# A change to a kernel

A Trainium2 kernel in raw Bass. Each change is traced through the code before it is run; then its result is given, and at the end why.

## The inputs

From the reference program:

~~~python
kernel_name = 'mk_prb_d4_jaxref_r8_d00b11'
~~~

The reference program's inputs, by name, type and shape:

~~~text
L0_attn_x: float32 [1, 1024, 256]
L0_attn_Wqd: float32 [256, 64]
L0_attn_Wqu: float32 [64, 256]
L0_attn_Wqr: float32 [64, 1024]
L0_attn_Wkvd: float32 [256, 64]
L0_attn_Wku: float32 [64, 256]
L0_attn_Wvu: float32 [64, 256]
L0_attn_Wkr: float32 [256, 64]
L0_attn_Wo: float32 [256, 256]
L0_ffn_W_gate: float32 [16, 256]
L0_ffn_W_qkv: float32 [768, 256]
L1_attn_Ws: float32 [256, 32]
L1_attn_Wa: float32 [256, 32]
L1_attn_Wo: float32 [256, 256]
L1_attn_bo: float32 [256]
L1_ffn_SU_ug: float32 [256]
L1_ffn_SU_dp: float32 [1024]
L1_ffn_Wscale_ug: float32 [2048]
L1_ffn_Wscale_dp: float32 [256]
L1_ffn_W_up: float32 [1024, 256]
L1_ffn_W_gate: float32 [1024, 256]
L1_ffn_W_down: float32 [256, 1024]
L2_attn_w_qkv: float32 [768, 256]
L2_attn_w_out: float32 [256, 256]
L2_ffn_gate_w: float32 [8, 256]
L2_ffn_w_gate: float32 [8, 128, 256]
L2_ffn_w_up: float32 [8, 128, 256]
L2_ffn_w_down: float32 [8, 256, 128]
L2_ffn_sh_gate: float32 [256, 256]
L2_ffn_sh_up: float32 [256, 256]
L2_ffn_sh_down: float32 [256, 256]
L2_ffn_se_gate_w: float32 [1, 256]
L3_attn_Wq: float32 [256, 256]
L3_attn_bq: float32 [256]
L3_attn_Wk: float32 [256, 256]
L3_attn_bk: float32 [256]
L3_attn_Wv: float32 [256, 256]
L3_attn_bv: float32 [256]
L3_attn_Wg: float32 [256, 256]
L3_attn_bg: float32 [256]
L3_ffn_w1: float32 [704, 256]
L3_ffn_w2: float32 [704, 256]
L3_ffn_w3: float32 [256, 704]
~~~

## The kernel

This version passes the check below. Parts that the changes do not touch are left out, as marked.

~~~python
from contextlib import ExitStack
import numpy as np
import concourse.bass as bass
from concourse import mybir
F32, F32R, BF16 = mybir.dt.float32, mybir.dt.float32r, mybir.dt.bfloat16
ALU = mybir.AluOpType
ACT = mybir.ActivationFunctionType
AX = mybir.AxisListType.X
P = 128
T, D = 1024, 256
NT, DC = T // P, D // P
HALF = 512
H, HD, RD, LAT = 16, 16, 64, 64
GH = 4
NG = H // GH
HV, VW = HD + 1, 32
RANK = 32
INTER, E, F3 = 1024, 8, 704
FC = INTER // P
# ... lines 20 to 24 left out
STACK = len(Q_PARTS) * HD
MLA = RD + HD
MLA_ONE = RD + 3 * HD
# ... lines 28 to 31 left out
        for part in range(1 + (j >= NT // 2)):
# ... lines 33 to 70 left out
READ, EXPONENTIAL = (368, 2.5), (400, 2)
MASKED, HANDOVER, SHORT = 1900, 480, 600
class Pace:
# ... lines 74 to 78 left out
    def unit(self, columns, width, reads=1):
# ... lines 80 to 88 left out
def points_of(groups, i, kt):
    heads = GH if kt < NT // 2 else GH // 2
# ... lines 91 to 152 left out
    through, n = {}, 0
    for name, count in names:
        n += count
        through[name] = n
    return through
def build(nc, ins, out):
    with ExitStack() as ctx:
# ... lines 160 to 164 left out
        def over(base, name, shape, at=0):
            return nc.alloc_sbuf_tensor_at(name, shape, F32R, offset=offset[base] + 4 * at)
        def sem(name):
            return ctx.enter_context(nc.semaphore(name))
# ... lines 169 to 177 left out
        Kg = sb("Kg", [P, T], BF16)
# ... lines 179 to 181 left out
        OT = sb("OT", [P, T])
        WA = sb("WA", [P, 7186])
        WB = sb("WB", [P, 4352])
        identf = sb("identf", [P, P])
# ... lines 186 to 206 left out
        head = sb("head", [P, GH])
# ... lines 208 to 230 left out
        psA = ctx.enter_context(nc.psum_tensor("psA", [P, 2, 2 * HALF], F32))
# ... lines 232 to 243 left out
        part = carve(WA)
# ... lines 245 to 250 left out
        part = carve(WA)
        w_qkv2, w_o2 = part(DC, 3 * D), part(DC, D)
# ... lines 253 to 257 left out
        part = carve(WB)
        w_up, w_dn, ws_dp = part(DC, INTER), part(FC, D), part(D)
        part = carve(Ks[:, 4 * T:])
        w_gt, h256, w_o1, w_sa = part(DC, INTER), part(DC, D), part(DC, D), part(DC, 2 * RANK)
        bo1 = part(D)
        part = carve(WB)
        w31, w32, w33 = part(DC, F3), part(DC, F3), part(F3C, D)
        part = carve(W3q)
# ... lines 266 to 269 left out
        lat = OT
# ... lines 271 to 277 left out
        def slot(t, n, rows=P, base=0):
            return t[base:base + rows, n * T:(n + 1) * T]
        def split_place(u):
            if u < 2:
                b = (Pr[:, 6 * T:6 * T + 3 * HALF], WA[:, w_qkv0_at:w_qkv0_at + 3 * HALF])[u]
                return (slot(Pr, 2), xnT[:, 1, :])[u], b.bitcast(BF16).rearrange("p (s t) -> p s t", s=3)
            if u == 6:
                flat = gate[:].rearrange("p c t -> p (c t)")
                return OT[:], flat[:, 0:3 * HALF].bitcast(BF16).rearrange("p (s t) -> p s t", s=3)
# ... lines 287 to 292 stand in the diff
            if p < 2:
                return slot(Pr, p), slot(Pr, 4 + p)
            return slot(WB, p % 2), slot(WB, 2) if p % 2 == 0 else slot(Qs, 7) if p == 3 else xnT[:, 0, :]
        key_stack = WA[:, 6784:6784 + NT * (STACK + 2) // 2].bitcast(BF16).rearrange("p (j s) -> p j s", j=NT)
        def masked_keys(h):
            return fT[:].rearrange("p c t -> p (c t)").bitcast(BF16)[:, h * T:(h + 1) * T]
        def tile_cols(j):
            return slice(j * P, (j + 1) * P)
        def gate_filled(m):
            return A["gate2 first"] - 1 + m if m < 2 else A["oT2"] + m - 1
# ... lines 303 to 306 left out
        def piece_sources(m):
            c = tile_cols(m % E)
# ... lines 309 to 315 left out
        d_q2 = dram("d_q2", (3, D, T), BF16)
        d_k2 = dram("d_k2", (3, D, T), BF16)
# ... lines 318 to 355 left out
        A = numbered(
# ... lines 357 to 419 left out
        consts_in, w0_in, w1_in, w2_in, w3_in, moe_in, w1b_in, w3m_in = (
            sem(n) for n in ("consts_in", "w0_in", "w1_in", "w2_in", "w3_in", "moe_in", "w1b_in", "w3m_in"))
        a_filled, a_drained, d_filled, d_drained = (
            sem(n) for n in ("a_filled", "a_drained", "d_filled", "d_drained"))
# ... lines 424 to 433 left out
        ident_in, w0b_in = sem("ident_in"), sem("w0b_in")
# ... lines 435 to 444 left out
        split_done, late_split_done = sem("split_done"), sem("late_split_done")
        split_stored = [sem(f"split_stored{n}") for n in range(3)]
        mla_in, rest_in = ([sem(f"{s}{n}") for n in range(2)] for s in ("mla_in", "rest_in"))
# ... lines 448 to 453 stand in the diff
        se_args, se_ready, comb_ready, comb_out = (
            sem(n) for n in ("se_args", "se_ready", "comb_ready", "comb_out"))
        comb_in = [sem(f"comb_in{e}") for e in range(E)]
# ... lines 457 to 464 left out
        N_CONSTS, N_W0, N_W0B, N_W1, N_W1B, N_W2, N_W3, N_W3M, N_MOE = 7, 7, 3, 4, 5, 7, 5, 4, 1
        block = ctx.enter_context(nc.Block())
        @block.sync
        def _(sp):
            def load(dst, src, s):
                sp.dma_start(dst, src).then_inc(s, 16)
# ... lines 471 to 490 left out
            def nope_store(u, part):
                load((d_qn, d_kn)[u // 2][part, tile_cols(u % 2), :], nope_place(u)[part], nope_stored)
            def rope_store(p, part):
                load(d_qr[part, tile_cols(p), :], rope_place(p)[1 - part], rope_stored)
# ... lines 495 to 499 left out
            halves = [slice(half * HALF, (half + 1) * HALF) for half in range(2)]
            nope_high = ((Qr, RD, HD, d_qn[0]), (Kr, RD, HD, d_kn[0]))
            nope_rest = ((Qr, RD + HD, HD, d_qn[0]), (Qr, RD + 2 * HD, HD, d_qn[1]),
                         (Kr, RD + HD, HD, d_kn[1]), (Kr, RD + 2 * HD, HD, d_kn[0]))
            def load_high(i, half):
                load_mla(i, halves[half], ((Qr, 0, RD, d_qr[0]), *nope_high), mla_in[half])
            def load_rest(i, half):
                load_mla(i, halves[half], (*nope_rest, (Qr2, 0, RD, d_qr[0]), (Qr2, RD, RD, d_qr[1])), rest_in[half])
            def load_stack(i):
# ... lines 509 to 518 stand in the diff
                    load(Ks[:].bitcast(BF16)[STACK:STACK + 1, o:o + GH * T], ins["c_ones4b"].bitcast(BF16), s)
            def place_nope(u, part, heads, row, s):
                t = (Qr, Kr)[u // 2]
                for h in heads:
                    load(slot(t, h, HD, row).bitcast(F32), nope_place(u)[part][h * HD:(h + 1) * HD, :], s)
            sp.wait_ge(v_cleared, 3)
            load(Kr[MLA_ONE:MLA_ONE + 1, 0:GH * T].bitcast(F32), onesf[0:GH * T // P, :], kr_in)
            sp.wait_ge(nope_cut, 1)
            place_nope(0, 0, (0, 1), RD, first_in[0])
            sp.wait_ge(nope_cut, 2)
            place_nope(2, 0, (0, 1), RD, first_in[0])
            sp.wait_ge(kr_ready, 1)
# ... lines 531 to 535 left out
            place_nope(0, 0, range(GH), RD + HD, first_rest_in)
            place_nope(2, 0, range(GH), RD + 2 * HD, first_rest_in)
            sp.wait_ge(nope_low, 1)
            place_nope(0, 1, range(GH), RD + 2 * HD, first_rest_in)
            sp.wait_ge(nope_low, 2)
            place_nope(2, 1, range(GH), RD + HD, first_rest_in)
            for p in range(2):
                sp.wait_ge(rope_low, p + 1)
                for k in range(2):
                    load(slot(Qr2, 2 * p + k, RD, RD).bitcast(F32), rope_place(p)[0][k * RD:(k + 1) * RD, :], first_rest_in)
            def store_rotated(p):
                sp.wait_ge(rope_high, p + 1)
                rope_store(p, 0)
                sp.wait_ge(rope_low, p + 1)
# ... lines 550 to 553 left out
            sp.wait_ge(split_done, 1)
            load(d_gq[:, tile_cols(0), :].rearrange("s d t -> d s t"), split_place(0)[1], split_stored[0])
            for u in (1, 3):
                sp.wait_ge(nope_low, 2 + u // 2 + 1)
                for part in range(2):
                    nope_store(u, part)
            sp.wait_ge(nope_stored, 16 * 8)
            sp.wait_ge(split_stored[0], 16)
            load_stack(1)
            for i in GROUPS[0]:
                if i == 1:
                    sp.wait_ge(split_done, 2)
                    load(d_gq[:, tile_cols(1), :].rearrange("s d t -> d s t"), split_place(1)[1], split_stored[1])
                if is_mla(i) and i < 2 * NG - 2:
                    store_rotated(i + 2)
                    store_rotated(i + 3)
                    sp.wait_ge(rope_stored, 16 * 2 * (i + 2))
                    if i == 0:
                        load_stack(3)
                    sp.wait_ge(a_filled, scored(i, NT // 2 - 1))
                    load_high(i + 2, 0)
                    sp.wait_ge(a_filled, A[f"att{i}"])
# ... lines 576 to 578 left out
                if i in (1, 3):
                    sp.wait_ge(a_filled, A[f"att{i}"])
                    sp.wait_ge(split_stored[1], 16)
# ... lines 582 to 587 left out
                if i == 2 * NG - 2:
                    sp.wait_ge(a_filled, A[f"att{i}"])
# ... lines 590 to 594 left out
            sp.wait_ge(d_drained, DU[f"o{2 * NG - 1}"])
            load(w_qkv2, tiles("Wqkv2T"), w2_in)
            load(w_o2, tiles("Wo2T"), w2_in)
            load(w_rt2, tiles("Wrt2T"), w2_in)
            load(w_eg, tiles("WegT"), w2_in)
            load(w_eu, tiles("WeuT"), w2_in)
            load(w_sg, tiles("WsgT"), w2_in)
            load(w_sd, tiles("WsdT"), w2_in)
            sp.wait_ge(d_drained, DU["mrowL1"])
            load(Q1[3 * RANK:3 * RANK + 1, :].bitcast(F32), mrow[0:NT, :], mrow_in)
            sp.wait_ge(d_drained, DU["down1"])
            load(w31, tiles("w31T"), w3_in)
            load(w32, tiles("w32T"), w3_in)
            full = F3 // P
# ... lines 609 to 621 stand in the diff
                    sp.wait_ge(split_stored[1], 16 * 2)
                    load_stack(GROUPS[2][0])
                if u == 2:
                    load_stack(GROUPS[2][1])
            sp.wait_ge(split_stored[0], 16 * 3)
            sp.wait_ge(split_stored[2], 16)
            sp.wait_ge(a_filled, A["v2"] + GH)
            load_stack(GROUPS[2][2])
            load_stack(GROUPS[2][3])
            sp.wait_ge(a_drained, A["cT"])
            load(d_cb, seT, comb_out)
            sp.wait_ge(comb_out, 16)
            sp.wait_ge(pv_done, NT * (LAST + 1) - 1)
            for e in range(E // 2):
                load(slot(Pr, e), d_cb[e:e + 1, :].broadcast_to([P, T]), comb_in[e])
            sp.wait_ge(pv_done, NT * (LAST + 1))
            for e in range(E // 2, E):
                load(slot(Pr, e), d_cb[e:e + 1, :].broadcast_to([P, T]), comb_in[e])
            sp.wait_ge(d_drained, DU[f"o{LAST}"])
# ... lines 641 to 643 left out
            sp.wait_ge(d_filled, DU["gsum"] + 2 * 4)
            load(w_ed, ins["WedT"].rearrange("(e p) n -> p e n", p=P), moe_in)
            for u in range(NT // 2):
                sp.wait_ge(d_drained, DU["down3"] - NT // 2 + u + 1)
                load(out.rearrange("(j p) d -> p j d", p=P)[:, 2 * u:2 * u + 2, :], x[:, 2 * u:2 * u + 2, :], stored)
            sp.wait_ge(stored, 16 * NT // 2)
        @block.gpsimd
        def _(pool):
            steps = [0]
            def link(instr):
                steps[0] += 1
                instr.then_inc(pool_step, 1)
                pool.wait_ge(pool_step, steps[0])
            def clear_values():
                link(pool.memset(Vh[:], 0.0))
                for j in range(NT):
# ... lines 660 to 670 stand in the diff
            pool.memset(onesf[:], 1.0).then_inc(v_cleared, 1)
            pool.wait_ge(w0_in, 16 * N_W0)
            h2 = RD // 2
# ... lines 674 to 680 left out
            pool.tensor_tensor(wq_low[:], WA[:, 2 * DC * P:2 * DC * P + 2 * T], wq_high[:],
                               ALU.subtract).then_inc(q_parts_ready, 1)
            pool.wait_ge(kr_ready, 1)
            pool.tensor_tensor(Kr2[0:RD, :], kr, slot(Kr, 0, RD).bitcast(F32), ALU.subtract).then_inc(kr_ready, 1)
            def rope_add(p):
                pool.wait_ge(d_drained, DU[f"rope{p}"])
                v, b = rope_place(p)
                pool.tensor_tensor(v, v, b, ALU.add).then_inc(rope_sum, 1)
            def rope_rest(p):
                pool.wait_ge(rope_high, p + 1)
                v, b = rope_place(p)
                pool.tensor_tensor(v.bitcast(F32R), v, b, ALU.subtract).then_inc(rope_low, 1)
            def nope_rest(u):
                pool.wait_ge(a_drained, A[f"nope{u}"])
                high_part, v = nope_place(u)
                pool.tensor_tensor(v.bitcast(F32R), v, high_part, ALU.subtract).then_inc(nope_low, 1)
# ... lines 697 to 701 left out
            def split_step(u, k, done=split_done):
                v, b = split_place(u)
                if k == 0:
                    link(pool.tensor_copy(b[:, 0], v))
                elif k == 1:
                    link(pool.tensor_tensor(v, v, b[:, 0], ALU.subtract))
                elif k == 2:
                    link(pool.tensor_copy(b[:, 1], v))
                else:
                    pool.tensor_tensor(b[:, 2], v, b[:, 1], ALU.subtract).then_inc(done, 1)
            def split(u, filled, done=split_done):
                pool.wait_ge(a_drained, filled)
                for k in range(4):
                    split_step(u, k, done)
# ... lines 716 to 718 left out
            def mask_exponentials(i, kt):
# ... lines 720 to 722 left out
                pool.affine_select(out=block_, in_=block_, pattern=[[0, GH], [1, P]], compare_op=ALU.is_ge, fill=0.0,
                                   base=0, channel_multiplier=-1).then_inc(masked, 1)
            STEPS_AT = (0, 4, 8, 12, 13, 14, 14, 14, 14)
            steps_1 = [(s, q, op) for s in range(3) for q in range(0, FC, 2 << s) for op in (ALU.add, ALU.subtract)]
            def butterfly(s, q, op):
# ... lines 728 to 730 left out
                done = pool.tensor_tensor(b[:, lo if op == ALU.add else hi], a[:, lo], a[:, hi], op)
# ... lines 732 to 752 left out
            def weights_low(cut, low, w, high_part):
                pool.wait_ge(cut, 1)
                for c in range(DC):
                    pool.tensor_tensor(low[:, c, :], w[:, c, :], high_part[:, c, :], ALU.subtract).then_inc(low1_ready, 1)
# ... lines 757 to 759 left out
            pool.tensor_tensor(Q1[RANK:2 * RANK, :], qk1[0:RANK, :], Q1[0:RANK, :], ALU.subtract).then_inc(q1_low, 1)
            pool.wait_ge(q1_low, 1)
            weights_low(gt_cut, gt_low, w_gt, gt_high)
            for c in range(DC):
                pool.wait_ge(xh_cut, c + 1)
                pool.tensor_tensor(xh_low[:, c, :], fT[:, c, :], xh_high[:, c, :], ALU.subtract).then_inc(xh_split, 1)
            pool.wait_ge(dn_cut, 2)
# ... lines 767 to 776 stand in the diff
                    op = pool.tensor_tensor(low, w, high_part, ALU.subtract)
                op.then_inc(piece_split, 1)
            for i in GROUPS[2]:
                for kt in range(NT):
# ... lines 781 to 791 left out
            pool.tensor_tensor(ed_low[:, 0:E // 2], w_ed[:, 0:E // 2], ed_high[0][:], ALU.subtract).then_inc(ed_split, 1)
            pool.wait_ge(w3m_cut, 1)
            pool.wait_ge(hid2_split, E)
            pool.tensor_tensor(w3m_low[:], w3m, w3m_high[:], ALU.subtract).then_inc(w3m_split, 1)
# ... lines 796 to 800 left out
        def _(act):
            n = [0]
            def take():
                n[0] += 1
                act.wait_ge(a_filled, n[0])
                return psA[:, (n[0] - 1) % 2, :]
            def copy_units(dsts):
                for dst in dsts:
                    src = take()
                    act.activation(dst, src[0:dst.shape[0], :] if len(dst.shape) == 2 else src, ACT.Copy).then_inc(a_drained, 1)
            def copy_half(dst, half):
                src = take().rearrange("p (c t) -> p c t", c=DC)
                act.activation(dst[:, :, half * HALF:(half + 1) * HALF], src, ACT.Copy).then_inc(a_drained, 1)
# ... lines 814 to 832 left out
            def attention(groups):
                for i in groups:
                    for kt in range(NT):
# ... lines 836 to 840 left out
                        if (i, kt) == (LAST, 1):
                            act.wait_ge(se_args, 1)
                            act.activation(sig3[:], lr[:, 9, 0:3 * NT].rearrange("p (j s) -> p j s", s=3), ACT.Exp,
                                           scale=-1.0).then_inc(se_ready, 1)
# ... lines 845 to 851 left out
                        if kt < NT // 2:
                            for h in range(GH):
                                src = take()
                                act.activation(place[:, h, q0:T], src[:, q0:T], ACT.Exp,
                                               scale=score_scale(i)).then_inc(a_drained, 1)
                        else:
                            for h in range(0, GH, 2):
                                src = take().rearrange("p (h t) -> p h t", h=2)
                                act.activation(place[:, h:h + 2, q0:T], src[:, :, q0 - HALF:HALF], ACT.Exp,
                                               scale=score_scale(i)).then_inc(a_drained, 1)
# ... lines 862 to 916 left out
            act.activation(lat_parts[0:LAT, :], src[0:LAT, :], ACT.Copy).then_inc(a_drained, 1)
            src = take()
            act.activation(nope_place(0)[0].bitcast(F32R), src, ACT.Copy).then_inc(nope_cut, 1)
            act.activation(nope_place(0)[1], src, ACT.Copy).then_inc(a_drained, 1)
            act.wait_ge(kr_sum, 1)
            act.activation(slot(Kr, 0, RD), kr, ACT.Copy)
            act.activation(slot(Kr, 1, RD), kr, ACT.Copy).then_inc(kr_ready, 1)
            src = take()
            act.activation(nope_place(2)[0].bitcast(F32R), src, ACT.Copy).then_inc(nope_cut, 1)
            rope_cut(0)
            act.activation(nope_place(2)[1], src, ACT.Copy).then_inc(a_drained, 1)
            rope_cut(1)
            for item in PRE0:
                if item == ("nope", 1) or item == ("nope", 3):
                    nope(item[1])
                elif item[0] == "qr2":
                    act.wait_ge(rope_placed, 2)
                    act.activation(Qr2[0:RD, :], Qr[0:RD, 0:GH * T].bitcast(F32), ACT.Copy).then_inc(qr2_ready, 1)
                elif item[0] == "gq":
                    copy_units([split_place(item[1])[0]])
                elif item[0] == "router":
                    act.activation(rt[:, 0, :], take()[:, 0:NT * H], ACT.Copy).then_inc(a_drained, 1)
# ... lines 939 to 946 left out
            act.activation(up_high[:], w_up, ACT.Copy).then_inc(up_cut, 1)
            def first_values(u):
                src = take().rearrange("p (j d) -> p j d", d=D)
                act.activation(V1[:, 4 * u:4 * u + 4, 0:D], src, ACT.Copy).then_inc(a_drained, 1)
            act.wait_ge(pv_done, NT * 2 * NG)
            act.activation(OT[:, HALF:T], psO[:, HALF:T], ACT.Copy).then_inc(o_drained, 1)
# ... lines 953 to 959 left out
            act.activation(Q1[0:RANK, :], q, ACT.Copy).then_inc(q1_ready, 1)
            act.wait_ge(k1_ready, 1)
            act.activation(Q1[2 * RANK:3 * RANK, :], q, ACT.Copy).then_inc(a_drained, 1)
            first_values(1)
            act.wait_ge(w1b_in, 16 * N_W1B)
            act.activation(gt_high[:], w_gt, ACT.Copy).then_inc(gt_cut, 1)
            act.activation(gam[:, 0:1], ln[:, 1, 0:1], ACT.Exp)
            def cut_transformed(c):
                act.wait_ge(a_drained, A["xh"] - DC + c + 1)
                act.activation(xh_high[:, c, :], fT[:, c, :], ACT.Copy).then_inc(xh_cut, 1)
            copy_units([fT[:, c, :] for c in range(DC)])
            for kt in range(NT):
                src = take()
                act.activation(slot(Pr, kt)[:, kt * P:T], src[:, kt * P:T], ACT.Exp,
                               scale=float(1.0 / np.sqrt(RANK))).then_inc(a_drained, 1)
            for c in range(DC):
                cut_transformed(c)
            def cut_hidden(m):
                act.wait_ge(d_drained, DU["pv1"] + 2 * (m + 1))
                act.activation(hid1_high[:, m, :], slot(Qs, m), ACT.Copy).then_inc(hid1_cut, 1)
            for m in range(FC):
# ... lines 981 to 983 left out
                act.activation(gate[:, m % 2, :], src, ACT.Silu,
                               scale=su[:, DC + 2 * FC + m:DC + 2 * FC + m + 1]).then_inc(a_drained, 1)
                if m >= 2:
                    cut_hidden(m - 2)
                else:
                    act.wait_ge(d_filled, DU["pv1"])
                    half = slice(m * FC // 2, (m + 1) * FC // 2)
# ... lines 991 to 1007 stand in the diff
            maxima_row(GROUPS[2][0])
            attention(GROUPS[2])
            for m in range(E + DC):
# ... lines 1011 to 1019 left out
                if DC <= m <= E:
                    act.activation(hid2_high[:, m - DC, :], slot(Qs, m - DC), ACT.Copy).then_inc(hid2_cut, 1)
                if m == E:
                    act.wait_ge(d_drained, DU["gsum"] + 2 * E)
                    act.activation(hid2_high[:, E - 1, :], slot(Qs, E - 1), ACT.Copy).then_inc(hid2_cut, 1)
                if m == E - 1:
                    act.wait_ge(moe_in, 16 * N_MOE)
                    for half in range(2):
                        act.activation(ed_high[half][:], w_ed[:, half * E // 2:(half + 1) * E // 2],
                                       ACT.Copy).then_inc(ed_cut, 1)
            act.wait_ge(w3m_in, 16 * N_W3M)
            act.wait_ge(d_filled, DU["up2"])
            act.activation(w3m_high[:], w3m, ACT.Copy).then_inc(w3m_cut, 1)
            for half, pieces in ((0, (0, 1, 2)), (1, (3,))):
                std(chosen=pieces)
                src = take().rearrange("p (c t) -> p c t", c=DC)
                act.activation(xn_high[:, :, half * HALF:(half + 1) * HALF], src, ACT.Copy).then_inc(high3_ready, 1)
# ... lines 1037 to 1043 left out
            def cut(m):
                act.wait_ge(d_drained, DU["q3"] + 2 * (m + 1))
                r = f3_rows(m)
                act.activation(slot(hid_high, HIGH_PLACES[m], r), slot(Ks, m, r), ACT.Copy).then_inc(hid_cut, 1)
# ... lines 1048 to 1058 left out
        def _(dve):
# ... lines 1060 to 1065 left out
            def link(instr):
                steps[0] += 1
                instr.then_inc(dve_step, 1)
                dve.wait_ge(dve_step, steps[0])
# ... lines 1070 to 1079 left out
            def norm(tiles=(0, NT)):
# ... lines 1081 to 1084 left out
                dve.tensor_scalar(ln[:, 0, s], mv[:, s, 1], EPS_LN, None, ALU.add).then_inc(ln_var, 1)
# ... lines 1086 to 1092 left out
                for j in js:
                    dve.tensor_scalar(xn[:, j, :], x[:, j, :], mv[:, j, 0:1], ln[:, 4, j:j + 1],
                                      ALU.subtract, ALU.mult).then_inc(xn_ready, 1)
            norms = [0]
            def rope(p):
# ... lines 1098 to 1101 left out
                elif p == 5:
                    dve.wait_ge(a_drained, A["gq1"])
                for dst, table in zip(rope_place(p), (cos, sin)):
                    for half in range(2):
                        c = slice(half * HALF, (half + 1) * HALF)
                        dve.tensor_tensor(dst[:, c], take(), table[:, c], ALU.mult).then_inc(d_drained, 1)
                if p == 0:
                    dve.wait_ge(d_drained, n[0])
                    v, b = rope_place(p)
                    dve.tensor_tensor(v, v, b, ALU.add).then_inc(first_sum, 1)
            def first_of(dst, eq, best, width, rank):
# ... lines 1113 to 1125 stand in the diff
                    dve.tensor_reduce(mx[:, j, part, h0:h0 + nh], src, AX, ALU.max).then_inc(d_drained, 1)
            def negated_maxima(heads):
                dve.wait_ge(d_drained, n[0])
                dve.tensor_reduce(mneg[:, 0:heads, :], mx[:, :, :, 0:heads].rearrange("p j s h -> p h j s"),
                                  AX, ALU.max, negate=True).then_inc(max_ready, 1)
# ... lines 1131 to 1133 left out
            def maxima_rows(dst, rows):
# ... lines 1135 to 1137 left out
                dst = dst[0:rows, :]
                dve.tensor_copy(dst.bitcast(F32R) if dst.dtype == F32 else dst,
                                src[0:rows, 0:P]).then_inc(d_drained, 1)
            def outputs(i, halves=(0, 1)):
                for b in halves:
# ... lines 1143 to 1145 left out
                    cols = slice(g * GH * HD, (g + 1) * GH * HD)
# ... lines 1147 to 1246 left out
            def query_latent():
                dve.wait_ge(a_drained, A["lat"])
                dve.tensor_tensor(lat_parts[LAT:P, :], lat[0:LAT, :], lat_parts[0:LAT, :],
                                  ALU.subtract).then_inc(q_parts_ready, 1)
            def key_rope():
# ... lines 1252 to 1257 left out
                dve.tensor_tensor(kr, kr, kr_t, ALU.add).then_inc(kr_sum, 1)
            def router():
                logits, shifted = (rt[:, k, :].rearrange("p (j h) -> p j h", h=H) for k in range(2))
                small = rt[:, 3, :].rearrange("p (k j) -> p k j", j=NT)
                dve.wait_ge(a_drained, A["router"])
                link(dve.tensor_reduce(small[:, 0], logits, AX, ALU.max))
                top = small[:, 0].unsqueeze(2).broadcast_to([P, NT, H])
                dve.tensor_tensor(shifted, logits, top, ALU.subtract).then_inc(rt_shift, 1)
# ... lines 1266 to 1277 left out
            def selected(j):
                by_dim = lambda v: v.rearrange("p (s d h) -> p s d h", s=2, h=H)
                by_head = lambda v: v.rearrange("p (s h d) -> p s h d", s=2, h=H)
# ... lines 1281 to 1312 left out
            at(f"o{2 * NG - 1}")
            link(dve.memset(K1[3 * RANK:3 * RANK + 1, :].bitcast(F32), 1.0))
            dve.memset(V1[:, :, D:D + 1], 1.0).then_inc(ones1_ready, 1)
            dve.wait_ge(a_filled, A["qk1"])
            k = psA[RANK:2 * RANK, (A["qk1"] - 1) % 2, :]
# ... lines 1318 to 1321 left out
            dve.tensor_tensor(K1[2 * RANK:3 * RANK, :], qk1[RANK:2 * RANK, :], K1[RANK:2 * RANK, :],
                              ALU.subtract).then_inc(parts1_ready, 1)
            for j, part, w in MAX1:
                dve.tensor_reduce(mx[:, j, part, 0:1], take()[:, 0:w], AX, ALU.max).then_inc(d_drained, 1)
# ... lines 1326 to 1331 stand in the diff
                link(dve.reciprocal(rec[:, 0, 0:1], src[:, D:D + 1]))
                dve.scalar_tensor_tensor(x[:, j, :], src[:, 0:D], rec[:, 0, 0:1], x[:, j, :],
                                         ALU.mult, ALU.add).then_inc(d_drained, 1)
                dve.wait_ge(d_drained, n[0])
                link(dve.tensor_tensor(x[:, j, :], x[:, j, :], bo1, ALU.add))
            at("pv1")
            def hidden_low(m):
                dve.wait_ge(hid1_cut, m + 1)
                dve.tensor_tensor(hid1_low[:, m, :], slot(Qs, m), hid1_high[:, m, :], ALU.subtract).then_inc(hid1_split, 1)
            for m in range(FC):
                dve.wait_ge(a_drained, A["s1"] + m + 1)
# ... lines 1343 to 1362 left out
            def experts_chosen():
                dve.wait_ge(d_drained, DU["rt2"])
                link(dve.tensor_reduce(m1, sc, AX, ALU.max))
                link(dve.tensor_tensor(eq, sc, spread(m1), ALU.is_equal))
                first_of(ind1, eq, best, E, rank)
                link(dve.tensor_scalar(t1, ind1, -1.0, 1.0, ALU.mult, ALU.add))
                link(dve.tensor_tensor(rest, sc, t1, ALU.mult))
                link(dve.tensor_scalar(t1, ind1, LOWEST, None, ALU.mult))
                link(dve.tensor_tensor(rest, rest, t1, ALU.add))
                link(dve.tensor_reduce(m2, rest, AX, ALU.max))
                link(dve.tensor_tensor(eq, rest, spread(m2), ALU.is_equal))
                first_of(ind2, eq, best, E, rank)
                link(dve.tensor_tensor(args[:, :, 0], m1, m2, ALU.subtract))
                link(dve.tensor_tensor(args[:, :, 1], m2, m1, ALU.subtract))
                dve.tensor_copy(args[:, :, 2], r9[0][:, :, E]).then_inc(se_args, 1)
            def experts_weighted():
                dve.wait_ge(se_ready, 1)
                link(dve.tensor_scalar(sig3[:], sig3[:], 1.0, None, ALU.add))
                link(dve.reciprocal(sig3[:], sig3[:]))
# ... lines 1382 to 1392 stand in the diff
            dve.tensor_copy(gam[:, 4:8], src[:, 0:4]).then_inc(d_drained, 1)
            at("gsum")
            dve.wait_ge(d_drained, n[0])
            link(dve.tensor_tensor(gam[:, 6:7], gam[:, 6:7], gam[:, 7:8], ALU.add))
            link(dve.tensor_scalar(gam[:, 4:7], gam[:, 4:7], 1.0 / (D * F3), EPS_Q, ALU.mult, ALU.add))
            link(dve.tensor_scalar(gam[:, 8:11], gam[:, 4:7], 0.5, None, ALU.mult))
            link(dve.tensor_scalar(gam[:, 4:7], gam[:, 4:7], -0.5, None, ALU.mult))
            pieces = [(k, *(t[0:(f3_rows(c) if k == 2 else P), c, :] for t in (w, q)))
                      for k, (w, q) in enumerate(((w31, q31), (w32, q32), (w33, q33))) for c in range(w.shape[1])]
            def quantise(k, v, dst):
# ... lines 1403 to 1405 left out
                link(dve.scalar_tensor_tensor(dst, v, gam[0:r, 8 + k:9 + k], tmp, ALU.is_gt, ALU.subtract))
            for m in range(E + DC):
# ... lines 1408 to 1411 left out
                def hidden2_low(e):
                    dve.wait_ge(hid2_cut, e + 1)
                    dve.tensor_tensor(hid2_low[:, e, :], slot(Qs, e), hid2_high[:, e, :],
                                      ALU.subtract).then_inc(hid2_split, 1)
# ... lines 1416 to 1421 left out
                if m == E:
                    dve.wait_ge(ed_cut, 2)
                    dve.tensor_tensor(ed_low[:, E // 2:E], w_ed[:, E // 2:E], ed_high[1][:], ALU.subtract).then_inc(ed_split2, 1)
# ... lines 1425 to 1436 left out
            def transformed_low(half):
                dve.wait_ge(high3_ready, half + 1)
                cols = slice(half * HALF, (half + 1) * HALF)
                src = psA[:, (A["xnT3"] - DC + half) % 2, :].rearrange("p (c t) -> p c t", c=DC)
                dve.tensor_tensor(xn_low[:, :, cols], src, xn_high[:, :, cols], ALU.subtract).then_inc(a_drained, 1)
# ... lines 1442 to 1450 left out
            for c in range(DC):
                dve.wait_ge(a_drained, A["xnT3"] + c + 1)
# ... lines 1453 to 1455 left out
                dve.tensor_tensor_scan(slot(Qs, 6 + c), onesf[:, 0:1].broadcast_to([P, T]), slot(Qs, 4 + c), 0.0,
                                       ALU.mult, ALU.add).then_inc(cum_ready, 1)
            at("v3")
            for c in range(DC):
                dve.wait_ge(a_drained, A["k3"] + c + 1)
# ... lines 1461 to 1481 left out
        def _(pe):
            na, nd = [0], [0]
            def a_unit():
                na[0] += 1
                if na[0] > 2:
                    pe.wait_ge(a_drained, na[0] - 2)
                return psA[:, (na[0] - 1) % 2, :]
# ... lines 1489 to 1501 left out
            def features(weights, rhs, chunks=None, halves=(0, 1), dst=None):
                dst = a_unit() if dst is None else dst
                for half in halves:
                    c = slice(half * HALF, (half + 1) * HALF)
                    terms = [(weights(k), rhs(k, c)) for k in (chunks or range(DC))]
                    op = product(dst[0:terms[0][0].shape[1], c], terms)
                if 1 in halves:
                    op.then_inc(a_filled, 1)
# ... lines 1510 to 1514 left out
            def normed(k, c):
                return xnT[:, k, c]
            def cols(w, a, b):
                return lambda k: w[:, k, a:b]
# ... lines 1519 to 1553 left out
            def maxima_unit(i, j, h0, nh, w, part):
# ... lines 1555 to 1557 left out
                rows = MLA if is_mla(i) else STACK
# ... lines 1559 to 1571 left out
            def maxima_transpose(i, heads):
                pe.wait_ge(max_ready, maxima_of(i))
                dst = d_unit()
                pe.transpose(dst[0:heads * NT, 0:P], mneg[:, 0:heads, :].rearrange("p h j -> p (h j)"),
                             identf[:]).then_inc(d_filled, 1)
# ... lines 1577 to 1586 left out
            def score_units(i, kt):
                rows = MLA_ONE + 1 if is_mla(i) else STACK + 1
                def one(heads):
                    dst = a_unit()
                    for b, h in enumerate(heads):
                        second = (Kr2[:, tile_cols(kt)], lambda lo, hi: Qr2[:, h * T + lo:h * T + hi]) if is_mla(i) else None
# ... lines 1593 to 1599 left out
                    op.then_inc(a_filled, 1)
# ... lines 1601 to 1619 left out
            def output_transposes(i, halves=(0, 1)):
# ... lines 1621 to 1624 left out
                for b in halves:
                    dst = d_unit()
                    for j in range(4):
                        op = pe.transpose(dst[:, tile_cols(j)], OT[:, tile_cols(4 * b + j)], identf[:])
                    op.then_inc(d_filled, 1)
            def arrived(i):
# ... lines 1631 to 1637 left out
                elif is_shared(i):
                    pe.wait_ge(shared_in[(i // 2) % 2], 16 * SHARED_DMAS * (i // 4 + 1))
                    pe.wait_ge(a_drained, A["gk"])
                else:
                    pe.wait_ge(stack_in[i % 4], 16 * STACK_DMAS)
# ... lines 1643 to 1657 stand in the diff
                    for j in KV_FIRST:
                        selected_unit(j)
                behind = None
                for i in groups:
# ... lines 1662 to 1672 left out
                    for kt in range(NT):
                        if i == 2 * NG - 1 and kt == OUT0_KT:
                            pe.wait_ge(d_drained, DU[f"o{2 * NG - 2}"])
# ... lines 1676 to 1681 left out
                        heads, one = score_units(i, kt)
# ... lines 1683 to 1719 left out
                        if i == 2 * NG - 1 and kt in DOWN0_AT:
                            pe.wait_ge(a_drained, A["oT0"])
# ... lines 1722 to 1727 left out
            def value_tile(j):
                if j % 4 == 0:
                    value_place[0] = a_unit()
                op = product(value_place[0][:, (j % 4) * D:(j % 4 + 1) * D],
                             [(xnT[:, k, tile_cols(j)], w_qkv2[:, k, 2 * D:3 * D]) for k in range(DC)])
                if j % 4 == 3:
                    op.then_inc(a_filled, 1)
# ... lines 1735 to 1829 left out
            pe.wait_ge(a_drained, A["xnT1"])
            values1(0, values_place)
            second, qk_place = a_unit(), a_unit()
            features(cols(w_sa, 0, 2 * RANK), normed, halves=(0,), dst=qk_place)
            transposed_half(xn, NT, 1, second)
            pe.wait_ge(a_drained, A["xnT1b"])
            features(cols(w_sa, 0, 2 * RANK), normed, halves=(1,), dst=qk_place)
            values1(1, a_unit())
            pe.wait_ge(a_drained, A["qk1"])
# ... lines 1839 to 1855 left out
            for kt in range(NT):
# ... lines 1857 to 1861 left out
                op.then_inc(a_filled, 1)
            at("s1", "mrowL1")
            pe.wait_ge(a_drained, A["s1"])
            for j in range(NT):
                dst = d_unit()
                product(dst[:, 0:D + 1], [(slot(Pr, kt)[:, tile_cols(j)], V1[:, kt, :]) for kt in range(j + 1)]).then_inc(d_filled, 1)
# ... lines 1868 to 1871 left out
            for m in range(FC):
                features(thrice(gt_high, gt_low, m), hadamard, range(3 * DC))
# ... lines 1874 to 1876 left out
            for u in range(NT // 2):
                dst = d_unit()
                for k in range(2):
                    t = tile_cols(2 * u + k)
# ... lines 1881 to 1884 left out
                                     [(hid1_high[:, m, t], dn_high[:, m, :]), (hid1_high[:, m, t], dn_low[:, m, :]),
                                      (hid1_low[:, m, t], dn_high[:, m, :])], start=m == 0, stop=m == FC - 1)
                op.then_inc(d_filled, 1)
            at("gate1", "down1")
# ... lines 1889 to 1896 stand in the diff
            def weights2(m, g):
                low = egu_low[:, g] if m < E else (sg_low, su_low)[g][:]
                return lambda k: low[:, k // 3, tile_cols(m % E)] if k % 3 == 1 else piece(m)[:, g, k // 3, :]
            for m in range(E + DC):
# ... lines 1901 to 1904 left out
                features(weights2(m, 0), parts2, range(3 * DC))
# ... lines 1906 to 1914 left out
            pe.wait_ge(a_drained, A["oT2"])
# ... lines 1916 to 1935 left out
            second = a_unit()
            key, (v00, v01, v10, v11) = a_unit(), [d_unit() for _ in range(4)]
            pe.wait_ge(high3_ready, 1)
            pe.wait_ge(a_drained, A["xnT3"] - 1)
# ... lines 1940 to 1943 left out
            for chunks in ((0, 1, 3, 4), (2, 5)):
                if 2 in chunks:
                    pe.wait_ge(a_drained, A["xnT3"])
# ... lines 1947 to 1949 left out
                if 2 in chunks:
                    k_op.then_inc(a_filled, 1)
# ... lines 1952 to 2037 left out
~~~

## The check

Each version is built for the chip and then run in the instruction-level simulator with its race detector on. The run must end, and the outputs must be finite and agree with the reference within bounds. A version can fail by a data race, a semaphore race, a deadlock, NaN or inf, wrong values, a read of memory that it has not written, or a refusal by the build. The simulator fills memory that was never written with NaN and refuses most reads of bytes that still belong to an earlier tile. The race detector takes semaphore waits and drains, with what follows from them, as order. Queue order serves between TensorE's matmuls and transposes, except in the row-tile case below; on another engine it does not order a compute instruction's write after an earlier compute instruction's read, whatever the distance. It also counts as data races, when nothing orders them, two engines on one PSUM bank and 32-partition quadrant, reads included; two matmuls from different row tiles of one tiling mode into one bank and quadrant; and two Pool instructions in which different Q7 cores both read or both write the same 16 partitions, the cores being counted from each operand's start partition. A wait on an engine's compute instruction covers its earlier compute instructions. Most reads of SBUF or PSUM bytes last written under another tensor's name are refused, padding included.

## Change 1, to the kernel above

~~~diff
--- before.py
+++ after.py
@@ -287,6 +287,7 @@
             b = 2560 * (u % 3)
             return (Pr[:, b:b + T],
                     Pr[:, b + T:b + 2560].bitcast(BF16).rearrange("p (s t) -> p s t", s=3))
+        w_q2, w_k2 = (t.rearrange("p (c n) -> p c n", c=DC) for t in (Kg[:].bitcast(F32), OT[:, 0:DC * D]))
         def nope_place(u):
             return slot(Qs, 4 + 2 * (u // 2)), slot(Qs, 5 + 2 * (u // 2))
         def rope_place(p):
@@ -448,6 +449,7 @@
         shared_in = [sem(f"shared_in{n}") for n in range(2)]
         stack_in = [sem(f"stack_in{n}") for n in range(4)]
         part0_cut, keys_masked, head_ready = sem("part0_cut"), sem("keys_masked"), sem("head_ready")
+        by_dimension = sem("by_dimension")
         max_ready, mrow_in = sem("max_ready"), sem("mrow_in")
         pv_done, masked = sem("pv_done"), sem("masked")
         butterflies, had_ready, ones1_ready = sem("butterflies"), sem("had_ready"), sem("ones1_ready")
@@ -509,10 +511,12 @@
                 g = head_group(i)
                 s = shared_in[(i // 2) % 2] if is_shared(i) else stack_in[i % 4]
                 o, rows = stack_place(i), slice(g * GH * HD, (g + 1) * GH * HD)
+                heads = slice(g % 2 * GH, (g % 2 + 1) * GH)
                 def parts(t, d, order):
                     for r, part in enumerate(order):
-                        load(t[:].bitcast(BF16)[r * HD:(r + 1) * HD, o:o + GH * T].rearrange("p (h t) -> p h t", h=GH),
-                             d[part, rows, :].rearrange("(h d) t -> d h t", d=HD), s)
+                        src = (d[part, rows, :].rearrange("(h d) t -> d h t", d=HD) if i < 2 * NG else
+                               d[part, tile_cols(g // 2), :].rearrange("(d h) t -> d h t", d=HD)[:, heads, :])
+                        load(t[:].bitcast(BF16)[r * HD:(r + 1) * HD, o:o + GH * T].rearrange("p (h t) -> p h t", h=GH), src, s)
                 parts(Qs, d_gq if i < 2 * NG else d_q2, Q_PARTS)
                 if i >= 2 * NG:
                     parts(Ks, d_k2, K_PARTS)
@@ -609,13 +613,9 @@
             load(w33[:, 0:full, :], ins["w33T"][0:full * P, :].rearrange("(c p) n -> p c n", p=P), w3_in)
             load(w33[0:F3 - full * P, full, :], ins["w33T"][full * P:F3, :], w3_in)
             load(su[:, 0:4 * DC], ins["b3"], w3_in)
-            for u in range(4):
-                n = 3 + u
-                if u == 0:
-                    sp.wait_ge(split_done, n)
-                else:
-                    sp.wait_ge(late_split_done, u)
-                load((d_q2, d_k2)[u % 2][:, tile_cols(u // 2), :].rearrange("s d t -> d s t"),
+            for u, n in enumerate((4, 3, 5, 6)):
+                sp.wait_ge(late_split_done, u + 1)
+                load((d_q2, d_k2)[(n + 1) % 2][:, tile_cols(u // 2), :].rearrange("s d t -> d s t"),
                      split_place(n)[1], split_stored[n % 3])
                 if u == 1:
                     sp.wait_ge(split_stored[0], 16 * 2)
@@ -660,11 +660,6 @@
                     op = pool.memset(Vh_heads(j)[:, :, HD:HV], 1.0)
                 op.then_inc(v_cleared, 1)
             pool.memset(otmp[:], 0.0).then_inc(spare_ready, 1)
-            link(pool.memset(head[:], 1.0))
-            link(pool.affine_select(out=head[:], in_=head[:], pattern=[[-HD, GH]], compare_op=ALU.is_ge, fill=0.0,
-                                    base=0, channel_multiplier=1))
-            pool.affine_select(out=head[:], in_=head[:], pattern=[[HD, GH]], compare_op=ALU.is_ge, fill=0.0,
-                               base=HD - 1, channel_multiplier=-1).then_inc(head_ready, 1)
             link(pool.memset(Vg[:], 0.0))
             clear_values()
             pool.memset(Vg[:, :, HD:HD + 1], 1.0).then_inc(v_cleared, 1)
@@ -767,10 +762,10 @@
             pool.tensor_tensor(dn_low[:], w_dn, dn_high[:], ALU.subtract).then_inc(dn_split, 1)
             pool.wait_ge(d_filled, DU["up1"])
             clear_values()
-            for u in (1, 2, 3):
+            for u, n in enumerate((4, 3, 5, 6)):
                 pool.wait_ge(a_drained, A["xnT2"] + u + 1)
-                for k in (1, 2, 3):
-                    split_step(3 + u, k, late_split_done)
+                for k in range(0 if n == 4 else 1, 4):
+                    split_step(n, k, late_split_done)
             def piece_low(m):
                 pool.wait_ge(piece_cut, m + 1)
                 for w, low, high_part in piece_sources(m):
@@ -991,17 +986,29 @@
                     act.activation(dn_high[:, half], w_dn[:, half], ACT.Copy).then_inc(dn_cut, 1)
             cut_hidden(FC - 2)
             cut_hidden(FC - 1)
+            act.wait_ge(w2_in, 16 * N_W2)
+            for w, a in ((w_q2, 0), (w_k2, D)):
+                for c in range(DC):
+                    by_head = w_qkv2[:, c, a:a + D].rearrange("p (u h d) -> p u d h", u=2, d=HD)
+                    op = act.activation(w[:, c, :].rearrange("p (u d h) -> p u d h", u=2, d=HD), by_head, ACT.Copy)
+            op.then_inc(by_dimension, 1)
             std()
             copy_units([xnT[:, c, :] for c in range(DC)])
-            for u in range(4):
-                v, b = split_place(3 + u)
+            for unit in (4, 3, 5, 6):
+                v, b = split_place(unit)
                 src = take()
-                act.activation(b[:, 0], src, ACT.Copy).then_inc(part0_cut, 1)
+                if unit == 4:
+                    act.wait_ge(head_ready, 1)
+                    for h in range(GH // 2):
+                        act.activation(masked_keys(h), src, ACT.Copy, scale=head[:, h:h + 1]).then_inc(keys_masked, 1)
+                    act.wait_ge(keys_masked, GH)
+                else:
+                    act.activation(b[:, 0], src, ACT.Copy).then_inc(part0_cut, 1)
                 act.activation(v, src, ACT.Copy).then_inc(a_drained, 1)
             act.wait_ge(v_cleared, 4)
             value_units()
             act.activation(gam[:, 0:1], ln[:, 1, 0:1], ACT.Exp)
-            act.wait_ge(late_split_done, 3)
+            act.wait_ge(late_split_done, 4)
             act.wait_ge(split_stored[0], 16 * 2)
             act.wait_ge(split_stored[1], 16 * 2)
             act.wait_ge(split_stored[2], 16)
@@ -1113,13 +1120,6 @@
                 link(dve.tensor_tensor(eq, eq, rank, ALU.mult))
                 link(dve.tensor_reduce(best, eq, AX, ALU.max))
                 link(dve.tensor_tensor(dst, eq, best.unsqueeze(2).broadcast_to([P, NT, width]), ALU.is_equal))
-            def split(u, filled, rows=P):
-                dve.wait_ge(a_drained, filled)
-                v, b = split_place(u)
-                v, b = v[0:rows], b[0:rows]
-                link(dve.tensor_tensor(v, v, b[:, 0], ALU.subtract))
-                link(dve.tensor_copy(b[:, 1], v))
-                dve.tensor_tensor(b[:, 2], v, b[:, 1], ALU.subtract).then_inc(split_done, 1)
             def row_maxima(units):
                 for j, part, h0, nh, w in units:
                     src = take()[:, 0:nh * w].rearrange("p (h k) -> p h k", h=nh)
@@ -1326,6 +1326,9 @@
             negated_maxima(1)
             maxima_rows(mrow, NT)
             at("mrowL1")
+            dve.wait_ge(ident_in, 16)
+            dve.tensor_reduce(head[:], identf[:].rearrange("p (d h) -> p h d", d=HD)[:, 0:GH, :], AX, ALU.add).then_inc(head_ready, 1)
+            dve.wait_ge(head_ready, 1)
             dve.wait_ge(w1b_in, 16 * N_W1B)
             for j in range(NT):
                 src = take()
@@ -1382,11 +1385,9 @@
                 link(dve.tensor_tensor(ind1, ind1, spread(sig3[:, :, 0]), ALU.mult))
                 link(dve.tensor_tensor(ind2, ind2, spread(sig3[:, :, 1]), ALU.mult))
                 dve.tensor_tensor(comb, ind1, ind2, ALU.add).then_inc(comb_ready, 1)
-            split(3, A["xnT2"] + 1)
-            dve.wait_ge(part0_cut, 2)
-            dve.wait_ge(head_ready, 1)
-            for h in range(GH):
-                dve.tensor_scalar(masked_keys(h), split_place(4)[1][:, 0], head[:, h:h + 1], None,
+            dve.wait_ge(a_filled, A["xnT2"] + 1)
+            for h in range(GH // 2, GH):
+                dve.tensor_scalar(masked_keys(h), psA[:, A["xnT2"] % 2, :], head[:, h:h + 1], None,
                                   ALU.mult).then_inc(keys_masked, 1)
             attention(GROUPS[2])
             src = take()
@@ -1643,15 +1644,15 @@
             def attention(groups):
                 if groups[0] > 0:
                     pe.wait_ge(keys_masked, GH)
-                    last_keys = None
+                    pe.wait_ge(part0_cut, 1)
                     for k, (j, part, h0, nh, w) in enumerate(MAX_UNITS):
                         maxima_unit(groups[0], j, h0, nh, w, part)
-                        if k == 3:
-                            last_keys = a_unit()
-                        if k in (3, 8):
-                            features(cols(w_qkv2, 3 * P, 4 * P), normed, halves=(k // 8,), dst=last_keys)
-                        if k >= 13 and k % 3 == 1 and k < 13 + 3 * NT:
-                            value_tile((k - 13) // 3)
+                        if k in (3, 10):
+                            second = a_unit()
+                        if k in (3, 7, 10, 14):
+                            features(cols((w_q2, w_k2)[k // 10], P, 2 * P), normed, halves=(int(k in (7, 14)),), dst=second)
+                        if k >= 18 and k % 2 == 0 and k < 18 + 2 * NT:
+                            value_tile((k - 18) // 2)
                     maxima_transpose(groups[0], GH)
                     arrived(groups[0])
                 if groups[0] == 0:
@@ -1889,8 +1890,9 @@
             transposed(xn, ready=2 * NT)
             pe.wait_ge(a_drained, A["xnT2"])
             pe.wait_ge(w2_in, 16 * N_W2)
-            for m in (0, 2, 1):
-                features(cols(w_qkv2, m * P, (m + 1) * P), normed)
+            pe.wait_ge(by_dimension, 1)
+            for w in (w_k2, w_q2):
+                features(cols(w, 0, P), normed)
             attention(GROUPS[2])
             pe.wait_ge(x2_split, DC)
             parts2 = lambda k, c: (x2_high, x2_high, x2_low)[k % 3][:, k // 3, c]
~~~

### Trace

1. The hunks, in order.
- H1: new views `w_q2` over `Kg` bitcast to F32 ([128, 2, 256]) and `w_k2` over `OT[:, 0:512]`.
- H2: new semaphore `by_dimension`.
- H3: `load_stack` reads `d_q2`/`d_k2` in "(d h)" row order for i >= 8.
- H4: SP stores splits in order 4, 3, 5, 6, waiting `late_split_done` 1..4.
- H5: Pool no longer builds `head` or raises `head_ready`.
- H6: Pool splits 4, 3, 5, 6, with step k=0 for unit 4 only.
- H7: ScalarE copies permuted weights, masks heads 0 and 1 from `psA`, waits `keys_masked` 4.
- H8: VectorE `split` removed.
- H9: VectorE builds `head` from `identf`.
- H10: VectorE masks heads 2 and 3 from `psA`.
- H11: TensorE waits `part0_cut` 1 and moves the second-chunk features and value tiles.
- H12: TensorE's first units become key chunk 0, then query chunk 0, after `by_dimension`.

2. Unit numbering. Let X = `A["xnT2"]`. TensorE now fills: X+1 key chunk 0, X+2 query chunk 0, X+3 query chunk 1 (k=3,7, `k // 10` = 0), X+4 key chunk 1 (k=10,14). ScalarE takes them as units 4, 3, 5, 6. SP's `(n + 1) % 2` gives 1, 0, 0, 1, so d_k2, d_q2, d_q2, d_k2, with `u // 2` = 0, 0, 1, 1. These agree. Four units before, four after; `part0_cut` rises three times. `split_stored[n % 3]` is 1, 0, 2, 0, so after u=1 both [0] and [1] stand at 32 as the waits ask, and [0] ends at 48.

3. Which PSUM bytes do H7 and H10 read? `take()` returns `psA[:, (n[0] - 1) % 2, :]`; with n = X+1 that is `psA[:, X % 2, :]`. VectorE reads `psA[:, A["xnT2"] % 2, :]`. It is the same slot: 1024 fp32 columns, 4 KiB per partition, two banks, all 128 partitions and so all four quadrants.

4. What orders the two readers? ScalarE:
- `act.wait_ge(a_filled, n[0])`, X+1
- `act.wait_ge(head_ready, 1)`
- two `activation(masked_keys(h), src, ...)` for h = 0, 1, each `then_inc(keys_masked, 1)`
- `act.wait_ge(keys_masked, GH)`
- `activation(v, src, ACT.Copy)`

VectorE:
- `dve.wait_ge(a_filled, A["xnT2"] + 1)`
- two `tensor_scalar(masked_keys(h), psA[...], ...)` for h = 2, 3, each raising `keys_masked`.

Both engines are released by the same increment of `a_filled`. `head_ready` was raised far earlier, at `mrowL1`, so it adds no order between these reads. The wait for `keys_masked` 4 comes after ScalarE's two masks; it orders only the final copy into `v`, and through `a_drained` the refill of the slot by TensorE.

5. Could a left-out VectorE line put its reads after ScalarE's? The diff shows the line before the new wait is the end of `experts_weighted`, a definition; the lines between 1343 and 1362 are left out. A wait there on `a_drained` X+1 would deadlock, since that increment needs VectorE's masks. `keys_masked` was raised only by VectorE in the passing code, so VectorE had no reason to wait on it, and ScalarE's masks raise nothing else. Could ScalarE come after VectorE? VectorE's masks raise only `keys_masked`, and ScalarE has no wait on it before h = 0. So neither order is given by any semaphore. The Trainium skill, "PSUM — Partial Sum Buffer", states that two different engines on one bank and quadrant at once raise a collision, a ScalarE read against a VectorE read included. The check counts the same pair as a data race. The finding: ScalarE's masks of heads 0, 1 and VectorE's masks of heads 2, 3 conflict on both banks of slot X % 2, on every schedule.

6. Is `keys_masked` itself a semaphore race? Four increments come from two engines, and both waits (`act` and `pe`) ask for `GH` = 4, the full count. Only all four meet it, in any order; that closes it.

7. Earlier accesses: H7's writes to `Kg` and `OT`. They come after `cut_hidden(FC - 1)` and `act.wait_ge(w2_in, 16 * N_W2)`, 112, seven loads as printed. SP issued those loads after `d_drained` reached `DU[f"o{2 * NG - 1}"]`, the drain of the last output transposes before them, in which TensorE reads `OT`. That also covers TensorE's earlier score matmuls on `Kg`. ScalarE's own write `OT[:, HALF:T]` was read by those transposes, so it finished first. Sizes: `Kg` is 2048 bytes per partition, 512 fp32, equal to DC * D. The writes are under the names `Kg` and `OT`, and `by_dimension` on the last copy covers the four.

8. `OT` is also `split_place(6)[0]`. ScalarE writes it after taking X+4, which TensorE raises on completing the half-1 matmul that reads `w_k2` columns 128..255; earlier reads of `w_k2` are covered by that wait. `OT` as attention output is written later still.

9. Operand legality. `w_q2` and `w_k2` are plain F32 stationary operands. The dtype that `carve` gives `w_qkv2`, and `product`, are left out, so whether F32 weights pair with `xnT` cannot be read from the printed lines. The 4-D patterns "p u d h" keep partitions in dim 0. `scale=head[:, h:h + 1]` is a [128, 1] fp32 pointer. `tensor_scalar` has one PSUM input.

10. `head`. Row p = d*8 + h within a chunk of 128, since "(u d h)" with u=2, d=16 leaves h=8. `identf` rearranged "p (d h) -> p h d" and summed over d gives 1 where p % 8 == h. For p=10, head 2 is 1. This matches heads 0..3 of chunk 0. `dve.wait_ge(ident_in, 16)` orders the read of `identf`, and `dve.wait_ge(head_ready, 1)` orders VectorE's later pointer read. H3 with g=1 takes heads 4..7 of chunk 0, g=2 heads 0..3 of chunk 1: consistent.

11. Removed blocks. H5 carried only `link` steps and `head_ready`, now raised once by VectorE. H8's split of unit 3 moves to Pool: it waits `a_drained` X+2, which covers ScalarE's `b[:, 0]` and `v`. TensorE's `part0_cut` 1 is now query chunk 0's part 0. Unit 4's `b[:, 0]` is written by Pool at k=0 after X+1. `late_split_done` reaches 4, matching ScalarE's wait.

12. Deadlock. At k=3 `a_unit` for X+3 waits `a_drained` X+1, which follows `keys_masked` 4, already awaited. At k=10 it waits X+2, after `part0_cut` 1. Value tiles run at k = 18, 20, ..., 32, needing 33 entries in `MAX_UNITS`; the old code reached k=34, so they exist. No cycle appears in these lines.

13. Weighing. Step 5's conflict has no ordering wait in either direction, so it holds on every schedule once unit X+1 is filled. The accesses before it that steps 7 and 10 list close. A build refusal over the F32 weights rests on unseen lines and is only possible. The forecast is a failure by a PSUM bank conflict between ScalarE and VectorE on `psA[:, X % 2, :]`.

Verdict before the run: it fails with a data race (chance of passing: 4 in 100).

### Result

The version failed with a data race.

~~~text
PsumBankConflict: PSUM bank conflict (core 0): Activation READ(psA) and the earlier DVE READ(psA) both use PSUM bank 0, partitions 0-31, and nothing orders them: the earlier instruction is DVE instruction #641 and engine Activation is only synchronized with DVE instructions through #639.
Prior Instruction I-3164 : DVE TensorScalarPtr out=[dt.bfloat16@fT_set+3072:[[4096, 128], [1, 1024]]] in=[dt.float32@psA_set:[[2048, 128], [1, 1024]], dt.float32@head_set+3:[[4, 128], [1, 1]]] op0=AluOpType.mult reverse0=False op1=AluOpType.bypass reverse1=False apply_transpose=False is_tensor_scalar_addr=False is_scalar_tensor_tensor=False is_tensor_tensor_scan=False negate_second_output=False  update:S[keys_masked]++1
Current Instruction I-1487 : ACT Activation wait:S[head_ready]>=1 out=[dt.bfloat16@fT_set:[[4096, 128], [1, 1024]]] in=[dt.float32@psA_set:[[2048, 128], [1, 1024]], 0, dt.float32@head_set:[[4, 128], [1, 1]], 0] func=ActivationFunctionType.Copy  update:S[keys_masked]++1
~~~

## Why change 1 failed

Another version passed the same check. Against the failing version:

~~~diff
--- before.py
+++ after.py
@@ -999,9 +999,10 @@
                 src = take()
                 if unit == 4:
                     act.wait_ge(head_ready, 1)
-                    for h in range(GH // 2):
-                        act.activation(masked_keys(h), src, ACT.Copy, scale=head[:, h:h + 1]).then_inc(keys_masked, 1)
-                    act.wait_ge(keys_masked, GH)
+                    for h in range(GH):
+                        act.activation(masked_keys(h)[:, 0:HALF], src[:, 0:HALF], ACT.Copy,
+                                       scale=head[:, h:h + 1]).then_inc(keys_masked, 1)
+                    act.wait_ge(keys_masked, 2 * GH)
                 else:
                     act.activation(b[:, 0], src, ACT.Copy).then_inc(part0_cut, 1)
                 act.activation(v, src, ACT.Copy).then_inc(a_drained, 1)
@@ -1386,8 +1387,8 @@
                 link(dve.tensor_tensor(ind2, ind2, spread(sig3[:, :, 1]), ALU.mult))
                 dve.tensor_tensor(comb, ind1, ind2, ALU.add).then_inc(comb_ready, 1)
             dve.wait_ge(a_filled, A["xnT2"] + 1)
-            for h in range(GH // 2, GH):
-                dve.tensor_scalar(masked_keys(h), psA[:, A["xnT2"] % 2, :], head[:, h:h + 1], None,
+            for h in range(GH):
+                dve.tensor_scalar(masked_keys(h)[:, HALF:T], psA[:, A["xnT2"] % 2, HALF:T], head[:, h:h + 1], None,
                                   ALU.mult).then_inc(keys_masked, 1)
             attention(GROUPS[2])
             src = take()
@@ -1643,7 +1644,7 @@
                     pe.wait_ge(stack_in[i % 4], 16 * STACK_DMAS)
             def attention(groups):
                 if groups[0] > 0:
-                    pe.wait_ge(keys_masked, GH)
+                    pe.wait_ge(keys_masked, 2 * GH)
                     pe.wait_ge(part0_cut, 1)
                     for k, (j, part, h0, nh, w) in enumerate(MAX_UNITS):
                         maxima_unit(groups[0], j, h0, nh, w, part)
~~~

The change makes two engines read one `psA` slot at once. ScalarE runs `act.activation(masked_keys(h), src, ACT.Copy, scale=head[:, h:h + 1])` for heads 0 and 1. VectorE runs `dve.tensor_scalar(masked_keys(h), psA[:, A["xnT2"] % 2, :], ...)` for heads 2 and 3. Each reads all 1024 fp32 columns, both banks, on all 128 partitions. One `a_filled` increment releases both, and `act.wait_ge(keys_masked, GH)` comes only after ScalarE's masks. The message names I-3164, head 3 (`head_set+3`), against I-1487, head 0, in bank 0. In the passing kernel VectorE masked from the SBUF copy `split_place(4)[1][:, 0]`, after `part0_cut`.

The rule comes from the message and from the Trainium skill, "PSUM — Partial Sum Buffer": two engines on one bank and quadrant at once collide, even when both only read.

The repair splits by column instead of by head. ScalarE reads `src[:, 0:HALF]` and VectorE reads `HALF:T`, 512 fp32 each, one bank each. Each engine masks four heads, giving eight increments, so both waits become `2 * GH`. ScalarE's whole-slot copy into `v` follows that wait. This cures the conflict rather than silencing the check.

A chip would be harmed too (not run): the reads can overlap, and that page reports a collision error and wrong read data.

The trace in hindsight. Steps 3 to 5 decided it: both engines read slot `A["xnT2"] % 2`, both banks, released by one `a_filled` increment, with the `keys_masked` wait placed after ScalarE's masks. Step 5 argued over left-out VectorE lines, and the message confirms that nothing orders the pair. Step 9 left the F32 weights `w_q2` and `w_k2` open on unseen lines; the build accepted them, since the run reached the simulator. Step 12 inferred the length of `MAX_UNITS` from the old loop, and step 7 leaned on left-out uses of `Kg`. The passing version keeps those lines, which settles both for the check.

To carry over. When work on one PSUM result is shared between ScalarE and VectorE, list the banks and quadrants each engine reads. Check that they are disjoint or that a semaphore orders the reads, because splitting by output alone leaves both engines on the same banks.
